# A change to a kernel

A Trainium2 kernel in Tile. Each change is traced through the code before it is run; then its result is given, and at the end why.

## The inputs

From the reference program:

~~~python
kernel_name = 'mk_decoder_postln_d2_seqx_r4_b2a90a'
~~~

The reference program's inputs, by name, type and shape:

~~~text
x: float32 [4, 512, 256]
ctx_1024: float32 [4, 64, 256]
mask_Bx1xSxS2_bf0: bool [4, 1, 512, 64]
L0_attn_W_qkv: float32 [256, 768]
L0_attn_b_qkv: float32 [768]
L0_attn_W_out: float32 [256, 256]
L0_attn_b_out: float32 [256]
L0_xattn_Wq: float32 [256, 256]
L0_xattn_bq: float32 [256]
L0_xattn_Wk: float32 [256, 256]
L0_xattn_bk: float32 [256]
L0_xattn_Wv: float32 [256, 256]
L0_xattn_bv: float32 [256]
L0_xattn_Wo: float32 [256, 256]
L0_xattn_bo: float32 [256]
L0_ffn_routing_W: float32 [8, 256]
L0_ffn_expert_bias: float32 [8]
L0_ffn_sW1: float32 [256, 128]
L0_ffn_sb1: float32 [128]
L0_ffn_sW2: float32 [128, 256]
L0_ffn_sb2: float32 [256]
L0_ffn_rW1: float32 [8, 256, 128]
L0_ffn_rb1: float32 [8, 128]
L0_ffn_rW2: float32 [8, 128, 256]
L0_ffn_rb2: float32 [8, 256]
L1_attn_W: float32 [768, 256]
L1_attn_b: float32 [768]
L1_xattn_q_w: float32 [256, 256]
L1_xattn_q_b: float32 [256]
L1_xattn_k_w: float32 [256, 256]
L1_xattn_k_b: float32 [256]
L1_xattn_v_w: float32 [256, 256]
L1_xattn_v_b: float32 [256]
L1_xattn_o_w: float32 [256, 256]
L1_xattn_o_b: float32 [256]
L1_ffn_w_router: float32 [256, 8]
L1_ffn_w1: float32 [8, 256, 512]
L1_ffn_w3: float32 [8, 256, 512]
L1_ffn_w2: float32 [8, 512, 256]
L1_ffn_sw1: float32 [256, 512]
L1_ffn_sw3: float32 [256, 512]
L1_ffn_sw2: float32 [512, 256]
~~~

## The kernel

This version passes the check below. Parts that the changes do not touch are left out, as marked.

~~~python
from contextlib import ExitStack
from itertools import cycle
import concourse.bass as bass
import concourse.tile as tile
from concourse import mybir
from concourse._compat import with_exitstack
from concourse.masks import make_identity
F32 = mybir.dt.float32
F32R = mybir.dt.float32r
BF16 = mybir.dt.bfloat16
U8 = mybir.dt.uint8
I32 = mybir.dt.int32
AF = mybir.ActivationFunctionType
ALU = mybir.AluOpType
AX = mybir.AxisListType
P = 128
B, S, D, H, DH = 4, 512, 256, 16, 16
SC = 64
NT = S // P
E0, H0 = 8, 128
E1, H1 = 8, 512
WIN = 64
EPS = 1e-5
NEG = -1e30
X0 = 0.45
LAG, WLEN, WN = 0.2, (1.0, 1.0, 0.6, 0.6), (26, 26, 17, 17)
ALIAS = {"x": "t"}
JT = (2 * B * S + E1 * (P - 1)) // P
STOP = None
@with_exitstack
def decoder_kernel(ctx: ExitStack, tc: tile.TileContext, a: dict, out: bass.AP):
    nc = tc.nc
    def bc(ap, axis, n):
        ap = ap.unsqueeze(axis)
        shape = list(ap.shape)
        shape[axis] = n
        return ap.to_broadcast(shape)
    cpool = ctx.enter_context(tc.tile_pool(name="const", bufs=1))
    act = ctx.enter_context(tc.tile_pool(name="acts", bufs=1))
    small = ctx.enter_context(tc.tile_pool(name="small", bufs=3))
    dram = ctx.enter_context(tc.tile_pool(name="dram", bufs=1, space=bass.MemoryType.DRAM))
    ps = {}
    def psum(name, **n_banks):
        if ps:
            ps["stack"].close()
        ps.update(n=n_banks, stack=ExitStack())
        ps["pool"] = ps["stack"].enter_context(
            tc.tile_pool(name=name, bufs=1, space=bass.MemoryType.PSUM, reuse_waits="tile")
        )
    def bank(name, dt=F32, tag="t"):
        tag = ALIAS.get(tag, tag) if "o" in ps["n"] else tag
        return ps["pool"].tile([P, 512], dt, tag=tag, name=name, bufs=ps["n"][tag])
    def banks(name, dt=F32):
        return ps["pool"].tile([P, 2, 512], dt, tag="s", name=name, bufs=ps["n"]["s"])
    ctx.callback(lambda: ps["stack"].close())
    psum("ps1", s=2, t=3, o=1)
    def load(name, pool=None, tag=None):
        t = (pool or cpool).tile(list(a[name].shape), F32, tag=tag or name, name=name + "_sb")
        nc.sync.dma_start(out=t, in_=a[name])
        return t
    def load_rows(name, pool=None, tag=None):
        t = (pool or cpool).tile(
            [P, a[name].shape[-1]], F32, tag=tag or name, name=name + "_sb"
        )
        nc.sync.dma_start(out=t, in_=a[name].partition_broadcast(P))
        return t
    def fl(ap):
        n = len(ap.shape) - 1
        if n == 1:
            return ap
        names = " ".join(f"a{i}" for i in range(n))
        return ap.rearrange(f"p {names} -> p ({names})")
    def slot(pool, tag, n, name):
        return pool.tile([P, 2, n], F32R, tag=tag, name=name)
    def staging(pool, tag, bufs):
        return lambda name: pool.tile([P, 1024], F32, tag=tag, name=name, bufs=bufs)
    def quarters(t):
        parts = cycle(t[:, i * 1024 : (i + 1) * 1024] for i in range(4))
        return lambda name: next(parts)
    def load_split(name, room, stage, off=0, eng="act"):
        shape = list(a[name].shape)
        n = 1
        for k in shape[1:]:
            n *= k
        src = a[name]
        if len(shape) > 2:
            names = " ".join(f"a{i}" for i in range(len(shape) - 1))
            src = src.rearrange(f"p {names} -> p ({names})")
        for o in range(0, n, 1024):
            m = min(1024, n - o)
            f = stage(f"{name}_f{o}")[:, :m]
            nc.sync.dma_start(out=f, in_=src[:, o : o + m])
            hi, lo = (room[:, i, off + o : off + o + m] for i in range(2))
            if eng == "act":
                nc.scalar.copy(hi, f)
            else:
                nc.vector.tensor_copy(hi, f)
            (nc.gpsimd if eng == "pool" else nc.vector).tensor_tensor(
                out=lo, in0=f, in1=hi.bitcast(F32), op=ALU.subtract
            )
        parts = [room[:, i, off : off + n] for i in range(2)]
        if len(shape) == 3:
            return tuple(v.rearrange("p (a b) -> p a b", a=shape[1]) for v in parts)
        if len(shape) == 4:
            return tuple(
                v.rearrange("p (a b c) -> p a b c", a=shape[1], b=shape[2]) for v in parts
            )
        return tuple(parts)
    def split(pool, shape, src, tag, name, bufs=2):
        hi = pool.tile(shape, F32R, tag=tag + "h", name=name + "h", bufs=bufs)
        lo = pool.tile(shape, F32R, tag=tag + "l", name=name + "l", bufs=bufs)
        nc.scalar.copy(hi, src)
        nc.vector.tensor_tensor(out=lo, in0=src, in1=hi.bitcast(F32), op=ALU.subtract)
        return hi, lo
    def mm3(o, terms, start=True, stop=True):
        n = len(terms)
        for i, ((lh, ll), (rh, rl)) in enumerate(terms):
            nc.tensor.matmul(o, lhsT=lh, rhs=rh, start=start and i == 0, stop=False)
            nc.tensor.matmul(o, lhsT=lh, rhs=rl, start=False, stop=False)
            nc.tensor.matmul(o, lhsT=ll, rhs=rh, start=False, stop=stop and i == n - 1)
    def part(hl, f):
        return f(hl[0]), f(hl[1])
    xs = [act.tile([P, NT, D], F32, tag=f"x{b}", name=f"x{b}") for b in range(B)]
    ident = cpool.tile([P, P], F32, tag="ident", name="ident")
    make_identity(nc, ident)
    ident_r = cpool.tile([P, P], F32R, tag="identr", name="identr")
    nc.vector.tensor_copy(ident_r, ident)
    ident_b = cpool.tile([P, P], BF16, tag="identb", name="identb")
    nc.vector.tensor_copy(ident_b, ident)
    tmp = xs[3][:, 0, :P]
    nc.gpsimd.memset(tmp, 0.0)
    nc.gpsimd.affine_select(
        out=tmp, in_=tmp, compare_op=ALU.is_ge, fill=NEG, base=0,
        pattern=[[-1, P]], channel_multiplier=1,
    )
    causal = cpool.tile([P, P], BF16, tag="causal", name="causal")
    nc.vector.tensor_copy(causal, tmp)
    wtmp = xs[3][:, 1, :SC]
    nc.gpsimd.memset(wtmp, 0.0)
    nc.gpsimd.affine_select(
        out=wtmp, in_=wtmp, compare_op=ALU.is_ge, fill=NEG, base=0,
        pattern=[[-1, SC]], channel_multiplier=1,
    )
    nc.gpsimd.affine_select(
        out=wtmp, in_=wtmp, compare_op=ALU.is_ge, fill=NEG, base=WIN,
        pattern=[[1, SC]], channel_multiplier=-1,
    )
    window = cpool.tile([P, 1, SC], BF16, tag="window", name="window")
    nc.vector.tensor_copy(window[:, 0], wtmp)
    zero_b = cpool.tile([P, P], BF16, tag="zerob", name="zerob")
    nc.vector.memset(zero_b, 0.0)
    own = cpool.tile([P, 8], F32, tag="own", name="own")
    nc.gpsimd.memset(own, 1.0)
    nc.gpsimd.affine_select(
        out=own, in_=own, compare_op=ALU.is_ge, fill=0.0, base=0,
        pattern=[[-DH, 8]], channel_multiplier=1,
    )
    nc.gpsimd.affine_select(
        out=own, in_=own, compare_op=ALU.is_ge, fill=0.0, base=DH - 1,
        pattern=[[DH, 8]], channel_multiplier=-1,
    )
    tri = cpool.tile([P, 8, 8], F32, tag="tri", name="tri")
    nc.gpsimd.memset(tri, 1.0)
    nc.gpsimd.affine_select(
        out=tri, in_=tri, compare_op=ALU.is_gt, fill=0.0, base=0,
        pattern=[[1, 8], [-1, 8]], channel_multiplier=0,
    )
    powc = cpool.tile([P, 2, 32], F32, tag="powc", name="powc")
    nc.gpsimd.memset(powc[:, 0], -0.5)
    nc.gpsimd.memset(powc[:, 1], 0.5)
    def transposed(b, pool, bias=None, q0=0, nq=NT, bufs=1, tag="t", name="x"):
        n = nq * P
        hi = pool.tile([P, 2, n], F32R, tag=f"{name}Th", name=f"{name}T{b}{q0}h", bufs=bufs)
        lo = pool.tile([P, 2, n], F32R, tag=f"{name}Tl", name=f"{name}T{b}{q0}l", bufs=bufs)
        per = min(2, 4 // nq)
        for c0 in range(0, 2, per):
            tp = bank(f"tp{name}{b}{q0}{c0}", tag=tag)
            cs = slice(c0, c0 + per)
            for c in range(c0, c0 + per):
                for q in range(nq):
                    o = (c - c0) * n + q * P
                    nc.tensor.transpose(
                        tp[:, o : o + P], xs[b][:, q0 + q, c * P : (c + 1) * P], ident
                    )
            tv = tp[:, : per * n].rearrange("p (c t) -> p c t", c=per)
            nc.scalar.copy(hi[:, cs], tv)
            nc.vector.tensor_tensor(
                out=lo[:, cs], in0=tv, in1=hi[:, cs].bitcast(F32), op=ALU.subtract
            )
        if bias is not None:
            x = xs[b][:, q0 : q0 + max(nq, 2)] if nq > 1 else xs[b]
            nc.gpsimd.tensor_tensor(out=x, in0=x, in1=bc(bias, 1, x.shape[1]), op=ALU.add)
        return hi, lo
    def layernorm(b, y, final=False, name="", qs=range(NT)):
        name = f"{name}{b}{qs[0]}"
        mv = small.tile([P, NT, 2], F32, tag="mv", name=f"mv{name}")
        for q in qs:
            st = small.tile([P, 6], F32, tag="st", name=f"st{name}{q}")
            nc.vector.bn_stats(out=st, in_=y[:, q])
            nc.vector.bn_aggr(out=mv[:, q, :], in_=st)
        rs = small.tile([P, NT], F32, tag="rs", name=f"rs{name}")
# ... lines 202 to 212 left out
    def residual(b, y):
        x = fl(xs[b]).rearrange("p (n k) -> p n k", n=2)
        nc.vector.tensor_tensor(out=x, in0=y, in1=x, op=ALU.add)
    def quarter(y, q):
        return y[:, q // 2, (q % 2) * D : (q % 2 + 1) * D]
    def top2(lg, n, name):
        g = w["wk"].tile([P, n, 8, 8], F32, tag="tk_g", name=f"tg{name}", bufs=1)
        e = w["wk"].tile([P, n, 8, 8], F32, tag="tk_e", name=f"te{name}", bufs=1)
        other, mine = bc(lg, 2, 8), bc(lg, 3, 8)
        nc.vector.tensor_tensor(out=g, in0=other, in1=mine, op=ALU.is_gt)
        nc.vector.tensor_tensor(out=e, in0=other, in1=mine, op=ALU.is_equal)
        nc.vector.tensor_tensor(out=e, in0=e, in1=bc(tri, 1, n), op=ALU.mult)
        nc.vector.tensor_add(g, g, e)
        m = small.tile([P, n, 8], F32, tag="tk_m", name=f"tm{name}", bufs=1)
        nc.vector.tensor_reduce(out=m, in_=g, op=ALU.add, axis=AX.X)
        nc.vector.tensor_scalar(out=m, in0=m, scalar1=2.0, scalar2=None, op0=ALU.is_lt)
        return m
    def router(b, xT, wr, name):
        p = bank(f"lg{name}{b}", tag="h")
        mm3(
            p[:8],
            [(part(wr, lambda v: v[:, kc, :]), part(xT, lambda v: v[:, kc, :])) for kc in range(2)],
        )
        t = w["wk"].tile([P, S], F32, tag="lgT", name=f"lgT{name}{b}")
        nc.scalar.copy(t[:8], p[:8])
        p = bank(f"lt{name}{b}", tag="h")
        for q in range(NT):
            nc.tensor.transpose(p[:, q * 8 : (q + 1) * 8], t[:8, q * P : (q + 1) * P], ident[:8, :8])
        return p[:, : NT * 8].rearrange("p (q e) -> p q e", q=NT)
    def run(g):
        for _ in g:
            pass
    def emit(*items):
        events = []
        for k, (t0, t1, g, n) in enumerate(items):
            for i in range(n):
                events.append((t0 + (t1 - t0) * i / n, k, i + 1 == n))
        for t, k, last in sorted(events):
            g = items[k][2]
            next(g, None)
            if last:
                run(g)
    def self_attention(pool, early, wts, prepare):
        wqkv, bqkv, wout, bout = wts
        st = []
        for n in range(2):
            t = early.tile([P, 8, 2, 64], F32R, tag=f"st{n}", name=f"st{n}", bufs=1)
            nc.gpsimd.memset(t.bitcast(F32), 0.0)
            if n:
                nc.gpsimd.memset(t[:, :, :, 32:34].bitcast(F32), 1.0)
            st.append(t)
        nms = []
        for i in range(2):
            nm = pool.tile([P, NT, 2, 64], F32R, tag=f"nm{i}", name=f"nm{i}", bufs=1)
            nc.gpsimd.memset(nm.bitcast(F32), 0.0)
            nms.append(nm)
        VW = DH + 1
        vas = []
        for i in range(2):
            va = pool.tile([P, 16, (NT - 1) * VW + 32], F32, tag=f"va{i}", name=f"va{i}", bufs=1)
            nc.gpsimd.memset(va, 0.0)
            for q in range(NT):
                nc.gpsimd.memset(va[:, :, q * VW + DH], 1.0)
            vas.append(va)
        scale = (2 * D) ** -0.5
        def project(b, pr, res):
            toks = slice(2 * pr * P, 2 * (pr + 1) * P)
            xf = early.tile([P, 2, 2 * P], F32, tag="xf", name=f"xf{b}{pr}")
            nc.sync.dma_start(out=xf, in_=a["xT"][:, b, :, toks])
            xT = split(early, [P, 2, 2 * P], xf, "x0", f"x0{b}{pr}", bufs=1)
            if pr == 0:
                nc.sync.dma_start(
# ... lines 285 to 287 left out
            vst = early.tile([P, 2, D], F32, tag="vst", name=f"vst{b}{pr}", bufs=1)
            fs = []
            pb = bank(f"pv{b}{pr}")
            for i in range(2):
                tok = slice(i * P, (i + 1) * P)
                pa = bank(f"pj{b}{pr}{i}")
                for o, w0, w1 in ((pa, 0, 512), (pb[:, i * D : (i + 1) * D], 512, 768)):
                    mm3(
                        o,
                        [
                            (
                                part(xT, lambda v: v[:, kc, tok]),
                                part(wqkv, lambda v: v[:, kc, w0:w1]),
                            )
# ... lines 302 to 304 left out
                f = early.tile([P, 2, H, DH], F32, tag="qkf", name=f"qkf{b}{pr}{i}", bufs=2)
                nc.vector.tensor_tensor(out=fl(f), in0=pa, in1=bqkv[:, :512], op=ALU.add)
                fs.append(f)
                yield
            nc.vector.tensor_tensor(
# ... lines 310 to 312 left out
            vd = dram.tile([2 * P, D], F32, tag="vd", name=f"vd{b}{pr}", bufs=2)
# ... lines 314 to 322 left out
            ts = [
                pool.tile([P, P, H], F32R, tag=f"T{n}", name=f"T{n}{b}{pr}", bufs=4)
                for n in range(2)
            ]
            for hc in range(2):
                cs = slice(8 * hc, 8 * hc + 8)
                for n in range(2):
# ... lines 330 to 348 left out
                    yield
            res["qk"].append([fl(t) for t in ts])
            if pr == 0:
                nc.gpsimd.tensor_tensor(out=xs[b], in0=xs[b], in1=bc(bout, 1, NT), op=ALU.add)
        def maxima(b, res, hl, pr):
            qT, kT = res["qk"][pr]
            h0 = hl * S
            m = small.tile([P, NT, 2], F32, tag="m", name=f"m{b}{pr}{hl}", bufs=4)
# ... lines 357 to 392 left out
        def products(b, res, hl, on):
# ... lines 394 to 396 left out
            for kbs in ((0,), (1,), (2, 3)):
# ... lines 398 to 400 left out
                for pr in range(2):
# ... lines 402 to 411 left out
                    pt = pool.tile([P, 2, S], F32, tag="p", name=f"p{b}{hl}{kbs[0]}{pr}", bufs=3)
                    nc.scalar.activation(pt[:, :, :n], sp[:, :, :n], AF.Exp, scale=scale)
                    for kb, o in zip(kbs, offs):
# ... lines 415 to 418 left out
                        )
                    pts.append(pt)
                for kb, o in zip(kbs, offs):
                    for q in range(NT):
# ... lines 423 to 432 left out
        def output(b, on):
            onv = on.rearrange("p (t c) -> p t c", c=H)
            ot = pool.tile([P, NT, H, DH], F32, tag="ot", name=f"ot{b}")
            for cg in range(4):
# ... lines 437 to 440 left out
                rz = small.tile([P, 4, NT], F32, tag="rz", name=f"rz{b}{cg}")
# ... lines 442 to 474 left out
        on = [None] * B
        def attend(b, hl):
            if hl == 0:
                on[b] = pool.tile([P, 4 * S], F32, tag="on", name=f"on{b}")
            yield from products(b, res[b], hl, on[b])
        def later(f, *args):
            yield from f(*args)
        emit(
            (0, 7, project(0, 0, res[0]), 7), (7, 14, project(0, 1, res[0]), 7),
            (7, 10, later(maxima, 0, res[0], 0, 0), 3), (14, 17, later(maxima, 0, res[0], 0, 1), 3),
        )
        items = [(0.1, 0.2, prepare(), 1)]
        for b in range(B):
            for hl in range(4):
                t = b + hl / 4
                items.append((t, t + 0.25, attend(b, hl), 3))
                if t:
                    for pr in range(2):
                        items.append(
                            (t - 0.25, t - 0.01, later(maxima, b, res[b], hl, pr), 3)
                        )
            if b:
                for pr in range(2):
                    items.append(
                        (b - 0.95 + 0.3 * pr, b - 0.6 + 0.3 * pr, project(b, pr, res[b]), 7)
                    )
                items.append((b, b + 0.25, later(lambda b: output(b, on[b]), b - 1), 6))
                if STOP != 0:
                    items.append((b + X0, b + X0 + 0.4, cross_attention(b - 1, 0), 18))
                    items.append((b + X0 + 0.4, b + X0 + 0.8, cross_attention(b - 1, 2), 18))
        emit(*items)
        return output(B - 1, on[B - 1])
    def context_keys(pool, b, c, k, name):
        kd = []
        for n in range(2):
            t = pool.tile([P, 8, SC], F32R, tag=f"kd{n}", name=f"kd{name}{n}{b}{c}")
            nc.gpsimd.tensor_tensor(
                out=t, in0=bc(k[n][:, c, b * SC : (b + 1) * SC].bitcast(F32), 1, 8),
                in1=bc(own, 2, SC), op=ALU.mult,
            )
            kd.append(fl(t))
        return kd
    def context_values(pool, ctxT, wv, bv, name):
        vds = []
        for b in range(B):
            vd = pool.tile([P, 8, 2, DH + 1], F32, tag=f"vd{b}", name=f"vd{name}{b}", bufs=1)
            nc.gpsimd.memset(vd, 0.0)
            vp = bank(f"cv{name}{b}", tag="x")
            for i in range(2):
# ... lines 524 to 538 left out
                )
            vds.append(vd)
        return vds
    def context_attention(pool, b, q0, nq, qT, vd, mask, wo, name):
# ... lines 543 to 546 left out
        sx = pool.tile([P, nq, 80], F32R, tag="sx", name=f"sx{b_}")
        nc.gpsimd.tensor_copy(sx[:, :, :SC], mask)
        oT = [
            pool.tile([P, 2, n], F32R, tag=f"xT{i}", name=f"oT{b_}{i}") for i in ("h", "l")
        ]
        for c in range(2):
            kd = context_keys(pool, b, c, w["k"], b_)
            nb = f"{b_}{c}"
            mx = small.tile([P, nq, 8], F32, tag=f"mx{nq}", name=f"mx{nb}", bufs=2)
# ... lines 556 to 575 left out
            mT = pool.tile([P, n], F32R, tag="mT", name=f"mT{nb}")
            nc.scalar.copy(mT[:80], tp[:80, :n])
            yield
            pT = pool.tile([P, 4, n], F32, tag="pT", name=f"pT{nb}")
            for j0 in range(0, 4, per):
                sp = bank(f"st{nb}{j0}", tag=tag)
                for k in range(per):
# ... lines 583 to 593 left out
                    )
                nc.scalar.activation(fl(pT[:, j0 : j0 + per]), sp, AF.Exp, scale=DH**-0.5)
                yield
            of = pool.tile([P, nq, P], F32, tag="of", name=f"of{nb}")
            op = bank(f"co{nb}", tag=tag)
            for q in range(nq):
                for j in range(4):
                    o = 34 * (4 * q + j)
                    nc.tensor.matmul(
                        op[:, o : o + 34], lhsT=pT[:, j, q * P : (q + 1) * P],
                        rhs=fl(vd[:, 4 * c + j]), start=True, stop=True,
                    )
            ov = op[:, : 4 * 34 * nq].rearrange("p (h e) -> p h e", e=DH + 1)
            z = small.tile([P, 8 * nq], F32, tag=f"z{nq}", name=f"z{nb}")
# ... lines 608 to 634 left out
    def cross_attention(b, q0, nq=2):
        pool = w["lw"]
        n = nq * P
        m8 = pool.tile([P, nq, SC], U8, tag="m8", name=f"m8{b}{q0}")
# ... lines 639 to 641 left out
        mask = pool.tile([P, nq, SC], BF16, tag="mask", name=f"mask{b}{q0}")
        nc.gpsimd.tensor_scalar_mul(mask, m8, NEG)
        xT = transposed(b, pool, w["bo0"], q0, nq, tag="x")
        yield
        qT = [pool.tile([P, 2, n], F32R, tag=f"q{i}", name=f"q{i}{b}{q0}") for i in ("h", "l")]
        p = bank(f"qp{b}{q0}", tag="x")
        for c in range(2):
            o = p[:, c * n : (c + 1) * n]
            cs = slice(c * P, (c + 1) * P)
            mm3(
                o,
                [
                    (part(w["wq0"], lambda v: v[:, kc, cs]), part(xT, lambda v: v[:, kc, :]))
                    for kc in range(2)
                ],
# ... lines 657 to 663 left out
        yield
        yield from context_attention(pool, b, q0, nq, qT, w["vd"][b], mask, w["wo0"], "a")
        layernorm(b, xs[b], name="xa", qs=range(q0, q0 + nq))
        yield
    def moe0(pool, mw, b, w):
        xT = transposed(b, pool, bufs=1, tag="h", name="e")
        yield
        lp = router(b, xT, w["wr0"], "a")
        lg = small.tile([P, NT, E0], F32, tag="lg", name=f"lg0{b}")
        nc.vector.tensor_tensor(out=lg, in0=lp, in1=bc(w["br0"], 1, NT), op=ALU.add)
        m = top2(lg, NT, f"a{b}")
        new = lambda n: small.tile([P, NT, E0], F32, tag="sp_" + n, name=f"sp{n}{b}", bufs=1)
# ... lines 676 to 696 left out
        cf = small.tile([P, NT, E0], F32, tag="cf", name=f"cf{b}", bufs=2)
# ... lines 698 to 702 left out
        cs = pool.tile([P, NT, 64], F32R, tag="cs", name=f"cs{b}", bufs=1)
# ... lines 704 to 712 left out
        cT = pool.tile([P, S], F32R, tag="cT", name=f"cT{b}", bufs=1)[:64]
# ... lines 714 to 726 left out
        def down(hT, e_):
            for q in range(NT):
                tok = slice(q * P, (q + 1) * P)
                mm3(
                    quarter(yp, q),
                    [(part(hT, lambda v: v[:, tok]), part(w["w2a"], lambda v: v[:, e_, :]))],
                    start=False, stop=e_ == E0 and q % 2 == 1,
                )
        prev = None
        for e_ in range(E0 + 1):
            hp = bank(f"h{b}{e_}", tag="h")
            mm3(
                hp,
                [
                    (part(w["w1a"], lambda v: v[:, kc, e_, :]), part(xT, lambda v: v[:, kc, :]))
                    for kc in range(2)
                ],
            )
            hf = pool.tile([P, S], F32, tag="hf", name=f"hf{b}{e_}", bufs=2)
# ... lines 746 to 750 left out
            hi = mw.tile([P, S], F32R, tag="hTh", name=f"hTh{b}{e_}", bufs=2)
            lo = mw.tile([P, S], F32R, tag="hTl", name=f"hTl{b}{e_}", bufs=2)
# ... lines 753 to 764 left out
    def query_softmax_attention(pool, wk, b, w):
        xT = transposed(b, wk, name="q", bufs=1)
        yield
        qk = []
        for n in range(2):
            hi = pool.tile([P, 2, S], F32R, tag=f"qk{n}h", name=f"qk{n}h{b}", bufs=1)
            lo = pool.tile([P, 2, S], F32R, tag=f"qk{n}l", name=f"qk{n}l{b}", bufs=1)
            for c in range(2):
# ... lines 773 to 775 left out
                mm3(
                    p,
                    [
                        (part(w["wqk1"], lambda v: v[:, kc, cs]), part(xT, lambda v: v[:, kc, :]))
                        for kc in range(2)
                    ],
# ... lines 782 to 788 left out
                yield
            qk.append((hi, lo))
        qT, kT = qk
        vh = pool.tile([P, NT, D], F32R, tag="v1h", name=f"v1h{b}", bufs=1)
        vl = pool.tile([P, NT, D], F32R, tag="v1l", name=f"v1l{b}", bufs=1)
        pr = pool.tile([P, 2, NT, S], F32R, tag="pr", name=f"pr{b}", bufs=1)
        ph, pl = pr[:, 0], pr[:, 1]
        for j in range(NT):
            tok = slice(j * P, (j + 1) * P)
            vp = bank(f"v1{b}{j}", tag="x")
            mm3(
                vp[:, :D],
                [
                    (part(xT, lambda v: v[:, kc, tok]), part(w["wv1"], lambda v: v[:, kc, :]))
                    for kc in range(2)
                ],
            )
            v = pool.tile([P, D], F32, tag="v1", name=f"v1{b}{j}", bufs=1)
# ... lines 807 to 815 left out
            mx = small.tile([P, 1], F32, tag="m1", name=f"m1{b}{j}")
            nc.vector.tensor_reduce(out=mx, in_=sp, op=ALU.max, axis=AX.X, negate=True)
            nc.vector.tensor_scalar_mul(mx, mx, 1.0 / D)
            z = small.tile([P, 1], F32, tag="z1", name=f"z1{b}{j}")
            pf = wk.tile([P, S], F32, tag="hf", name=f"pf{b}{j}", bufs=2)
# ... lines 821 to 844 left out
    def rotated(pool, p, bias, rope, which, name):
        t = pool.tile([P, 2, H, 2, 8], F32, tag="of", name=f"wx{name}")
        x, u = t[:, 0], t[:, 1]
        nc.vector.tensor_tensor(out=fl(x), in0=p, in1=bias, op=ALU.add)
        w = pool.tile([P, H, 2, 8], F32, tag="mT", name=f"ww{name}")
# ... lines 850 to 866 left out
    def window_attention(b):
        pool = w["lw"]
        xT = transposed(b, pool, w["bco"], nq=1, tag="x")
        yield
        p = bank(f"wq{b}", tag="x")
        mm3(
            p[:, :D],
            [
                (part(xT, lambda v: v[:, kc, :P]), part(w["cq"], lambda v: v[:, kc, :]))
                for kc in range(2)
            ],
        )
        tp = rotated(pool, p[:, :D], w["bcq"], w["rope"], 0, f"q{b}")
        qT = [pool.tile([P, 2, P], F32R, tag=f"q{i}", name=f"wq{i}{b}") for i in ("h", "l")]
        nc.scalar.copy(qT[0], tp)
        nc.vector.tensor_tensor(out=qT[1], in0=tp, in1=qT[0].bitcast(F32), op=ALU.subtract)
        yield
        yield from context_attention(pool, b, 0, 1, qT, w["vd"][b], window, w["co"], "b")
        layernorm(b, xs[b], name="wa")
        yield
    def gates(b, xT, w, m_all, cw_all):
        lg = small.tile([P, NT, E1], F32, tag="lg", name=f"lg1{b}")
        nc.vector.tensor_copy(lg, router(b, xT, w["wr1"], "b"))
        m = top2(lg, NT, f"b{b}")
        ts = slice(b * NT, (b + 1) * NT)
        nc.vector.tensor_copy(m_all[:, ts], m)
        mx = small.tile([P, NT], F32, tag="rmx", name=f"rmx{b}")
        nc.vector.tensor_reduce(out=mx, in_=lg, op=ALU.max, axis=AX.X)
        nc.vector.tensor_tensor(out=lg, in0=lg, in1=bc(mx, 2, E1), op=ALU.subtract)
        nc.scalar.activation(lg, lg, AF.Exp)
        cw = cw_all[:, ts]
        nc.vector.tensor_mul(cw, lg, m)
        nc.vector.tensor_reduce(out=mx, in_=cw, op=ALU.add, axis=AX.X)
        nc.vector.reciprocal(mx, mx)
        nc.vector.tensor_tensor(out=cw, in0=cw, in1=bc(mx, 2, E1), op=ALU.mult)
    def shared_expert(pool, b, xT, w):
        yp = banks(f"z{b}")
        for n in range(2):
            nc.tensor.matmul(yp[:, n], lhsT=ident_b, rhs=bc(zero_b, 1, 4), start=True, stop=False)
        def down(hT, fc):
            for q in range(NT):
                tok = slice(q * P, (q + 1) * P)
                mm3(
                    quarter(yp, q),
                    [(part(hT, lambda v: v[:, tok]), part(w["s2"], lambda v: v[:, fc, :]))],
                    start=False, stop=fc == 3 and q % 2 == 1,
                )
        prev = None
        for fc in range(4):
            fs = slice(fc * P, (fc + 1) * P)
            h1, h3 = bank(f"g1{b}{fc}", tag="h"), bank(f"g3{b}{fc}", tag="h")
            for o, n in ((h1, "s1"), (h3, "s3")):
                mm3(
                    o,
                    [
                        (part(w[n], lambda v: v[:, kc, fs]), part(xT, lambda v: v[:, kc, :]))
                        for kc in range(2)
                    ],
                )
            sg = pool.tile([P, S], F32, tag="hf", name=f"sg{b}{fc}", bufs=2)
            nc.scalar.activation(sg, h1, AF.Silu)
            nc.vector.tensor_tensor(out=sg, in0=h3, in1=sg, op=ALU.mult)
            hi = pool.tile([P, S], F32R, tag="hTh", name=f"gTh{b}{fc}", bufs=2)
            lo = pool.tile([P, S], F32R, tag="hTl", name=f"gTl{b}{fc}", bufs=2)
            nc.scalar.copy(hi, sg)
            nc.gpsimd.tensor_tensor(out=lo, in0=sg, in1=hi.bitcast(F32), op=ALU.subtract)
            yield
            if prev:
                down(*prev)
                yield
            prev = ((hi, lo), fc)
        down(*prev)
        yield
        residual(b, yp)
        nc.sync.dma_start(out=rows(acc, b), in_=xs[b])
        yield
    def dispatch(pool, wp, c, m, cw):
        n = B * NT
        keep = ("gs", "src", "dst", "eid")
        new = lambda shape, name, dt=F32: (wp if name in keep else pool).tile(
# ... lines 947 to 954 left out
        nc.tensor.matmul(pt[:, : n * E1], lhsT=c["before"], rhs=fl(mb), start=True, stop=True)
# ... lines 956 to 1020 left out
        for i in range(2):
            for half in range(2):
                ts = slice(8 * half, 8 * half + 8)
                ln = pool.tile([P, 8, P], F32R, tag="d_ln", name=f"d_ln{i}{half}", bufs=1)
                nc.vector.tensor_tensor(
                    out=ln, in0=bc(c["l128"], 1, 8), in1=bc(lf[:, i, ts], 2, P), op=ALU.is_equal
                )
                oh = pool.tile([P, 8, JT], F32, tag="d_oh", name=f"d_oh{i}{half}", bufs=1)
# ... lines 1029 to 1031 left out
                rv = pool.tile([P, 8, 4, JT], F32R, tag="d_rv", name=f"d_rv{i}{half}", bufs=1)
# ... lines 1033 to 1036 left out
                for u in range(8):
                    nc.tensor.matmul(
                        tab[:, : 4 * JT], lhsT=ln[:, u], rhs=fl(rv[:, u]),
                        start=i == 0 and half == 0 and u == 0, stop=i == 1 and half == 1 and u == 7,
                    )
# ... lines 1042 to 1059 left out
    def inc0(c, tot, new):
        t = new([B * NT, E1], "tot")
        nc.vector.tensor_copy(t, tot)
        return t
    def expert_tile(pool, j, xd, acc, src, dst, gs, eid, w):
# ... lines 1065 to 1069 left out
        xg = pool.tile([P, D], F32, tag="xg", name=f"xg{j}", bufs=3)
# ... lines 1071 to 1077 left out
        xt = pool.tile([P, 2, P], F32, tag="xt", name=f"xt{j}s", bufs=2)
# ... lines 1079 to 1086 left out
        sg = pool.tile([P, H1], F32, tag="esg", name=f"esg{j}", bufs=3)
        nc.scalar.activation(sg, hp[0], AF.Silu)
        nc.vector.tensor_tensor(out=sg, in0=hp[1], in1=sg, op=ALU.mult)
        yield
        ht = bank(f"ht{j}")
        for k in range(4):
            nc.tensor.transpose(ht[:, k * P : (k + 1) * P], sg[:, k * P : (k + 1) * P], ident)
        hT = pool.tile([P, 4, P], F32, tag="ehT", name=f"ehT{j}", bufs=2)
        nc.scalar.copy(fl(hT), ht)
        yield
        yp = bank(f"ey{j}")
        for k in range(4):
            nc.tensor.matmul(
                yp[:, :D], lhsT=hT[:, k], rhs=fl(own_w(w["e2"])[:, :, k]), start=k == 0, stop=k == 3
            )
        y = pool.tile([P, D], F32, tag="ye", name=f"ye{j}", bufs=2)
        nc.scalar.activation(y, yp[:, :D], AF.Copy, scale=gs[:, j : j + 1])
        nc.gpsimd.indirect_dma_start(
            out=acc, out_offset=bass.IndirectOffsetOnAxis(ap=dst[:, j : j + 1], axis=0),
            in_=y, in_offset=None, compute_op=ALU.add,
        )
        yield
    def dump():
        for b in range(B):
            nc.sync.dma_start(
                out=out[b * S : (b + 1) * S].rearrange("(q p) d -> p q d", p=P), in_=xs[b]
            )
    w = {}
    stacks = {}
    def open_pool(name, side):
        stacks[name] = ExitStack()
        return stacks[name].enter_context(
            tc.tile_pool(name=name, bufs=1, side=side, reuse_waits="tile")
        )
    def close(*names):
        for name in names:
            stacks.pop(name).close()
    def context_setup(wp, which):
        t = wp.tile([P, 2, 2, D], F32, tag="pT", name=f"ctx{which}")
        ctxT, wk = t[:, 0], t[:, 1]
        wv = wp.tile([P, 2, D], F32, tag="xTh", name=f"cwv{which}")
        rows = wp.tile([P, 2, D], F32, tag="qh", name=f"cb{which}")
        for v, n in ((ctxT, "ctxT"), (wk, ("wk0", "ck")[which]), (wv, ("wv0", "cv")[which])):
            nc.sync.dma_start(out=v, in_=a[n])
        bv, bk = rows[:, 0], rows[:, 1]
        nc.sync.dma_start(out=bv, in_=a[("bv0", "bcv")[which]].partition_broadcast(P))
        kh = wp.tile([P, 2, B * SC], F32R, tag="kh", name=f"kh{which}")
        kl = wp.tile([P, 2, B * SC], F32R, tag="kl", name=f"kl{which}")
        if which == 0:
            bk = load("bk0", wp)
            for c in range(2):
                kp = bank(f"kp{c}", tag="x")
                for kc in range(2):
                    nc.tensor.matmul(
                        kp[:, : B * SC], lhsT=wk[:, kc, c * P : (c + 1) * P], rhs=ctxT[:, kc, :],
                        start=kc == 0, stop=kc == 1,
                    )
                bc_ = bk[:, c : c + 1]
                nc.scalar.activation(kh[:, c, :], kp[:, : B * SC], AF.Identity, bias=bc_)
                nc.vector.scalar_tensor_tensor(
                    out=kl[:, c, :], in0=kp[:, : B * SC], scalar=bc_, in1=kh[:, c, :].bitcast(F32),
                    op0=ALU.add, op1=ALU.subtract,
                )
        else:
            nc.sync.dma_start(out=bk, in_=a["bck"].partition_broadcast(P))
            for i in range(2):
                p = bank(f"wk{i}", tag="x")
                for kc in range(2):
                    nc.tensor.matmul(
                        p[:, :D], lhsT=ctxT[:, kc, i * P : (i + 1) * P], rhs=wk[:, kc, :],
                        start=kc == 0, stop=kc == 1,
                    )
                tp = rotated(wp, p[:, :D], bk, w["rope"], 1, f"k{i}")
                ks = slice(i * P, (i + 1) * P)
                nc.scalar.copy(kh[:, :, ks], tp)
                nc.vector.tensor_tensor(
                    out=kl[:, :, ks], in0=tp, in1=kh[:, :, ks].bitcast(F32), op=ALU.subtract
                )
        w["k"] = (kh, kl)
        w["vd"] = context_values(wp, ctxT, wv, bv, "ab"[which])
    def output_biases(pool, stage, f):
        b2 = pool.tile([P, D], F32R, tag="b2", name="b2")
        one = load("first", stage)
        nc.sync.dma_start(out=f[:64, :D], in_=a["b2"])
        h = stage.tile([P, D], F32R, tag="v1", name="b2_h")
        nc.scalar.copy(h[:64], f[:64, :D])
        nc.vector.tensor_tensor(
            out=f[:64, D : 2 * D], in0=f[:64, :D], in1=h[:64].bitcast(F32), op=ALU.subtract
        )
        nc.vector.tensor_tensor(
            out=f[:64, 2 * D : 3 * D], in0=h[:64].bitcast(F32), in1=f[:64, D : 2 * D], op=ALU.subtract
        )
        nc.vector.scalar_tensor_tensor(
            out=b2[:64], in0=f[:64, 2 * D : 3 * D], scalar=one[:64], in1=f[:64, D : 2 * D],
            op0=ALU.mult, op1=ALU.add,
        )
        return b2
    lw = w["lw"] = open_pool("lw", "left")
    early = open_pool("p1b", "right")
    pool = open_pool("p1a", "right")
    wqkv = load_split("wqkv", slot(early, "wqkv", 1536, "wqkv"), staging(pool, "p", 3))
    bqkv = load_rows("bqkv", early)
    wout = load_split("wout", slot(pool, "wout", 512, "wout"), staging(pool, "p", 3))
    bout = load_rows("bout", early)
    def prepare():
        context_setup(lw, 0)
        for n in ("wq0", "wo0"):
            w[n] = load_split(n, slot(lw, n[:2], 512, n), staging(lw, "pT", 1))
        w["bq0"], w["bo0"] = load("bq0", lw), load_rows("bo0", lw, tag="bo")
        w["sel"] = lw.tile([P, 4 * P], F32R, tag="sel", name="sel")
        f = lw.tile([P, 1024], F32, tag="pT", name="sel_f")[:, : 4 * P]
        nc.sync.dma_start(out=f, in_=a["sel"])
        nc.scalar.copy(w["sel"], f)
        yield
    last = self_attention(pool, early, (wqkv, bqkv, wout, bout), prepare)
    psum("ps2", t=2, h=2, x=2, s=1)
    run(last)
    close("p1a", "p1b")
    if STOP == 0:
        close("lw")
        return dump()
    if STOP == 1:
        run(cross_attention(B - 1, 0))
        run(cross_attention(B - 1, 2))
        close("lw")
        return dump()
    mw = open_pool("mw", "right")
    wk = w["wk"] = open_pool("wk", "right")
    big = wk.tile([P, 4096], F32, tag="pr", name="stage1")
    stage = quarters(big)
    w["w1a"] = load_split("w1a", slot(mw, "w1", 2304, "w1a"), stage)
    w["w2a"] = load_split("w2a", slot(mw, "w2", 2304, "w2a"), stage)
    w["wr0"] = load_split("wr0", slot(mw, "wr", 16, "wr0"), stage)
    w["br0"] = load_rows("br0", mw)
    w["b1a"], w["b2"] = load("b1a", mw), output_biases(mw, wk, stage("b2_f"))
    w["sel2"] = wk.tile([P, 9], F32R, tag="sel2", name="sel2")
    f = stage("sel2_f")[:, :9]
    nc.sync.dma_start(out=f, in_=a["sel2"])
    nc.scalar.copy(w["sel2"], f)
    w["wqk1"] = load_split("wqk1", slot(wk, "wqk1", 1024, "wqk1"), stage)
    w["wv1"] = load_split("wv1", slot(wk, "wv1", 512, "wv1"), stage)
    w["bqk1"], w["bv1"] = load("bqk1", wk), load_rows("bv1", wk)
    def moe(b):
        yield from moe0(wk, wk, b, w)
    def query(b):
        yield from query_softmax_attention(wk, wk, b, w)
    items = [(0.0, 0.5, cross_attention(B - 1, 0), 18), (0.5, 1.0, cross_attention(B - 1, 2), 18)]
    if STOP == 2:
        emit(*items, *((b, b + 1, moe(b), 22) for b in range(B)))
        close("wk", "mw", "lw")
        return dump()
    c = {n: load(n, mw) for n in ("k16", "j", "t16", "lane1", "spare", "l128")}
    m_all = mw.tile([P, B * NT, E1], F32, tag="m_all", name="m_all")
    cw_all = mw.tile([P, B * NT, E1], F32, tag="cw_all", name="cw_all")
    xd = dram.tile([B * S, D], F32, tag="xd", name="xd")
    acc = dram.tile([B * S + P, D], F32, tag="acc", name="acc")
    rows = lambda t, b: t[b * S : (b + 1) * S].rearrange("(q p) d -> p q d", p=P)
    zero = wk.tile([P, S], F32, tag="hf", name="zero", bufs=2)[:, :D]
    nc.gpsimd.memset(zero, 0.0)
    nc.sync.dma_start(out=acc[B * S :], in_=zero)
    def prepare_rest():
        w["bco"], w["bcq"] = load_rows("bco", lw, tag="bo"), load_rows("bcq", lw)
        w["rope"] = load("rope", lw)
        context_setup(lw, 1)
        stage = staging(lw, "pT", 1)
        w["cq"] = load_split("cq", slot(lw, "wq", 512, "cq"), stage)
        w["co"] = load_split("co", slot(lw, "wo", 512, "co"), stage)
        w["wr1"] = load_split("wr1", slot(mw, "wr", 16, "wr1"), stage)
        r1, r2 = slot(mw, "w1", 2304, "s13"), slot(mw, "w2", 2304, "s2")
        for n, r, o in (("s1", r1, 0), ("s3", r1, 1024), ("s2", r2, 0)):
            w[n] = load_split(n, r, stage, off=o, eng="pool")
        yield
    def after_attention(b):
        yield from window_attention(b)
        if STOP is None:
            nc.sync.dma_start(out=rows(xd, b), in_=xs[b])
            xT = transposed(b, wk, bufs=1, tag="h", name="e")
            yield
            gates(b, xT, w, m_all, cw_all)
            yield
            if b < 2:
                yield from shared_expert(wk, b, xT, w)
    items += [(b, b + 1, moe(b), 22) for b in range(B)]
    items += [(b + 1 + LAG, b + 2 + LAG, query(b), 14) for b in range(B)]
    if STOP == 3:
        emit(*items)
        close("wk", "mw", "lw")
        return dump()
    items.append((4.0, 4.1, prepare_rest(), 1))
    times = (4.2, 5.2, 5.7, 6.2, 6.7)
    items += [(times[b], times[b] + WLEN[b], after_attention(b), WN[b]) for b in range(B)]
    emit(*items)
    close("wk", "mw") if STOP == 4 else close("wk")
    close("lw")
    if STOP == 4:
        return dump()
    psum("ps4", s=1, t=4, h=2)
    hk = open_pool("hk", "right")
    ew = open_pool("ew", "left")
    cb = {}
    bf = hk.tile([P, S], F32, tag="hf", name="before_f", bufs=2)[:, :P]
    nc.sync.dma_start(out=bf, in_=a["before"])
    c["before"] = hk.tile([P, P], BF16, tag="beforeb", name="before_b")
    nc.vector.tensor_copy(c["before"], bf)
    c["ones"] = hk.tile([P, P], BF16, tag="onesb", name="ones_b")
    nc.vector.memset(c["ones"], 1.0)
    src, dst, gs, eid = dispatch(hk, mw, c, m_all, cw_all)
    for n, shape in (("e1", [P, E1, 2, H1]), ("e3", [P, E1, 2, H1]), ("e2", [P, E1, 4, D])):
        w[n] = ew.tile(shape, F32, tag=n, name=n)
        for e in range(E1):
            nc.sync.dma_start(out=w[n][:, e], in_=a["g" + n[1]][e])
    for b in range(2, B):
        run(shared_expert(hk, b, transposed(b, hk, tag="h", name="e"), w))
    close("hk")
    psum("ps5", t=4, h=4)
    tk = open_pool("tk", "right")
    stages = [expert_tile(tk, j, xd, acc, src, dst, gs, eid, w) for j in range(JT)]
    for j in range(JT + 2):
        for d in range(3):
            if 0 <= j - d < JT:
                next(stages[j - d])
    for b in range(B):
        r = tk.tile([P, NT, D], F32, tag="rf", name=f"rf{b}", bufs=2)
        nc.sync.dma_start(out=r, in_=rows(acc, b))
        layernorm(b, r, final=True, name="fin")
    close("tk", "mw", "ew")
def _layouts(i):
    import numpy as np
    i = {k: np.asarray(v) for k, v in i.items()}
    f = np.float32
    def rows(w):
        return w.reshape(2, P, -1).transpose(1, 0, 2)
    o = {}
    x = i["x"].reshape(B * S, D)
    o["x"] = x
    o["xT"] = x.reshape(B, S, 2, P).transpose(3, 0, 2, 1)
    n = "L0_attn_"
    o["wqkv"] = i[n + "W_qkv"].reshape(2, P, H, 3, DH).transpose(1, 0, 3, 2, 4).reshape(P, 2, 3 * D)
    o["bqkv"] = i[n + "b_qkv"].reshape(H, 3, DH).transpose(1, 0, 2).reshape(1, 3 * D)
    o["wout"] = rows(i[n + "W_out"])
    o["bout"] = i[n + "b_out"][None]
    o["ctxT"] = i["ctx_1024"].reshape(B * SC, 2, P).transpose(2, 1, 0)
    o["mask"] = i["mask_Bx1xSxS2_bf0"].reshape(B, S, SC)
    n = "L0_xattn_"
    for c in "qkvo":
        o[f"w{c}0"] = rows(i[f"{n}W{c}"].T)
    for c in "qk":
        o[f"b{c}0"] = i[f"{n}b{c}"].reshape(2, P).T
    for c in "vo":
        o[f"b{c}0"] = i[f"{n}b{c}"][None]
    n = "L0_ffn_"
    o["wr0"] = rows(i[n + "routing_W"].T)
    o["br0"] = i[n + "expert_bias"][None]
    w1 = np.concatenate([i[n + "rW1"], i[n + "sW1"][None]])
    o["w1a"] = w1.reshape(E0 + 1, 2, P, H0).transpose(2, 1, 0, 3)
    o["b1a"] = np.concatenate([i[n + "rb1"], i[n + "sb1"][None]]).T
    o["w2a"] = np.concatenate([i[n + "rW2"], i[n + "sW2"][None]]).transpose(1, 0, 2)
    b2 = np.concatenate([i[n + "rb2"]] * 3 + [i[n + "sb2"][None]] * 2)
    o["b2"] = np.concatenate([b2, np.zeros((64 - len(b2), D), f)])
    first = np.ones((64, 1), f)
    first[16:24] = first[25:26] = 0
    o["first"] = first
    sel, sel2 = np.zeros((P, 4, P), f), np.zeros((P, 9), f)
    for h in range(8):
        cols = slice(h % 2 * SC, (h % 2 + 1) * SC)
        sel[:SC, h // 2, cols] = np.eye(SC)
        sel[[SC + h, SC + 8 + h], h // 2, cols] = 1
    for e in range(E0):
        sel2[[e, E0 + e], e] = 1
    sel2[24:26, E0] = 1
    o["sel"], o["sel2"] = sel.reshape(P, -1), sel2
    w, bias = i["L1_attn_W"].T, i["L1_attn_b"]
    o["wqk1"] = rows(w[:, : 2 * D])
    o["bqk1"] = bias[: 2 * D].reshape(4, P).T
    o["wv1"] = rows(w[:, 2 * D :])
    o["bv1"] = bias[None, 2 * D :]
    n = "L1_xattn_"
    for c in "qkvo":
        o["c" + c] = rows(i[f"{n}{c}_w"].T)
        o["bc" + c] = i[f"{n}{c}_b"][None]
    half = DH // 2
    freqs = (f(1.0) / f(10000.0) ** (np.arange(half, dtype=f) / f(half))).astype(f)
    ang = np.arange(P, dtype=f)[:, None] * freqs[None, :]
    cs = np.stack([np.cos(ang), np.sin(ang)], 1).astype(f)
    o["rope"] = np.stack([cs, np.concatenate([cs[:SC], cs[:SC]])], 1)
    n = "L1_ffn_"
    o["wr1"] = rows(i[n + "w_router"])
    for c in "13":
        o["g" + c] = i[f"{n}w{c}"].reshape(E1, 2, P, H1).transpose(0, 2, 1, 3)
        o["s" + c] = rows(i[f"{n}sw{c}"])
    o["g2"] = i[n + "w2"].reshape(E1, 4, P, D).transpose(0, 2, 1, 3)
    o["s2"] = i[n + "sw2"].reshape(4, P, D).transpose(1, 0, 2)
    lane = np.arange(P, dtype=f)
    row = lambda v: np.broadcast_to(np.asarray(v, f), (P, len(v)))
    o["k16"] = row(np.arange(16) * P)
    o["t16"] = row(np.arange(B * NT))
    o["j"] = row(np.arange(JT))
    o["l128"] = row(lane)
    o["lane1"] = lane[:, None] + 1
    o["spare"] = lane[:, None] + (B * S + 1)
    o["before"] = (lane[:, None] < lane[None, :]).astype(f)
    return {k: np.ascontiguousarray(v) for k, v in o.items()}
def kernel(**inputs):
    import concourse.bacc as bacc
    import numpy as np
    from concourse.bass_utils import run_bass_kernel_spmd
    nc = bacc.Bacc("TRN2", target_bir_lowering=False, num_devices=1)
    arrays, aps = {}, {}
    for name, v in _layouts(inputs).items():
        arrays[f"in_{name}"] = v
        aps[name] = nc.dram_tensor(
            f"in_{name}", v.shape, mybir.dt.from_np(v.dtype), kind="ExternalInput"
        ).ap()
    out = nc.dram_tensor("out_0", (B * S, D), F32, kind="ExternalOutput").ap()
    with tile.TileContext(nc, schedule_with_timeline_sim=True) as tc:
        decoder_kernel(tc, aps, out)
    r = run_bass_kernel_spmd(nc, [arrays], core_ids=[0])
    return np.asarray(r.results[0]["out_0"]).reshape(B, S, D)
~~~

## The check

Each version is built for the chip and then run in the instruction-level simulator with its race detector on. The run must end, and the outputs must be finite and agree with the reference within bounds. A version can fail by a data race, a semaphore race, a deadlock, NaN or inf, wrong values, a read of memory that it has not written, or a refusal by the build. The simulator fills memory that was never written with NaN and refuses most reads of bytes that still belong to an earlier tile. Tile gives a tile its slot at its first write; tiles of one tag take their slots in the order in which the code first writes them, while other ready work may be reordered; a deadlock over slots is found when the kernel is built. The race detector takes semaphore waits and drains, with what follows from them, as order. Queue order serves between TensorE's matmuls and transposes, except in the row-tile case below; on another engine it does not order a compute instruction's write after an earlier compute instruction's read, whatever the distance. It also counts as data races, when nothing orders them, two engines on one PSUM bank and 32-partition quadrant, reads included; two matmuls from different row tiles of one tiling mode into one bank and quadrant; and two Pool instructions in which different Q7 cores both read or both write the same 16 partitions, the cores being counted from each operand's start partition. A wait on an engine's compute instruction covers its earlier compute instructions. Most reads of SBUF or PSUM bytes last written under another tensor's name are refused, padding included.

## Change 1, to the kernel above

~~~diff
--- before.py
+++ after.py
@@ -23,7 +23,9 @@
 EPS = 1e-5
 NEG = -1e30
 X0 = 0.45
-LAG, WLEN, WN = 0.2, (1.0, 1.0, 0.6, 0.6), (26, 26, 17, 17)
+LAG, WLEN = 0.2, (1.0, 1.0, 1.0, 0.6)
+TP, WT = 1.05, (2.3, 3.3, 4.3, 5.3)
+SH = ((0, 4.3, 0.5), (1, 5.3, 0.6))
 ALIAS = {"x": "t"}
 JT = (2 * B * S + E1 * (P - 1)) // P
 STOP = None
@@ -1251,7 +1253,10 @@
         stage = staging(lw, "pT", 1)
         w["cq"] = load_split("cq", slot(lw, "wq", 512, "cq"), stage)
         w["co"] = load_split("co", slot(lw, "wo", 512, "co"), stage)
-        w["wr1"] = load_split("wr1", slot(mw, "wr", 16, "wr1"), stage)
+        w["wr1"] = load_split("wr1", slot(mw, "wr1", 16, "wr1"), stage)
+        yield
+    def prepare_shared():
+        stage = staging(lw, "pT", 1)
         r1, r2 = slot(mw, "w1", 2304, "s13"), slot(mw, "w2", 2304, "s2")
         for n, r, o in (("s1", r1, 0), ("s3", r1, 1024), ("s2", r2, 0)):
             w[n] = load_split(n, r, stage, off=o, eng="pool")
@@ -1260,21 +1265,22 @@
         yield from window_attention(b)
         if STOP is None:
             nc.sync.dma_start(out=rows(xd, b), in_=xs[b])
-            xT = transposed(b, wk, bufs=1, tag="h", name="e")
+            xT = transposed(b, wk, bufs=1, tag="h", name="g")
             yield
             gates(b, xT, w, m_all, cw_all)
             yield
-            if b < 2:
-                yield from shared_expert(wk, b, xT, w)
+    def shared(b):
+        yield from shared_expert(wk, b, transposed(b, wk, bufs=1, tag="h", name="e"), w)
     items += [(b, b + 1, moe(b), 22) for b in range(B)]
     items += [(b + 1 + LAG, b + 2 + LAG, query(b), 14) for b in range(B)]
     if STOP == 3:
         emit(*items)
         close("wk", "mw", "lw")
         return dump()
-    items.append((4.0, 4.1, prepare_rest(), 1))
-    times = (4.2, 5.2, 5.7, 6.2, 6.7)
-    items += [(times[b], times[b] + WLEN[b], after_attention(b), WN[b]) for b in range(B)]
+    items.append((TP, TP + 0.1, prepare_rest(), 1))
+    items.append((4.01, 4.02, prepare_shared(), 1))
+    items += [(WT[b], WT[b] + WLEN[b], after_attention(b), 17) for b in range(B)]
+    items += [(t, t + ln, shared(b), 9) for b, t, ln in SH]
     emit(*items)
     close("wk", "mw") if STOP == 4 else close("wk")
     close("lw")
~~~

### Trace

1. The hunks, in order.
 - Constants: `WLEN` becomes (1.0, 1.0, 1.0, 0.6). `WN` goes. `TP`, `WT` and `SH` come in.
 - `prepare_rest`: `wr1` moves to its own tag `"wr1"` in `mw`. The `s13`/`s2` loads (tags `w1`, `w2`, staged in `lw` tag `pT`) move to `prepare_shared`.
 - `after_attention`: its `transposed` takes `name="g"`, which gives new `wk` tags `gTh`, `gTl`. `shared_expert` becomes its own generator with tags `eTh`, `eTl`.
 - Items: `prepare_rest` at 1.05, `prepare_shared` at 4.01, `after_attention(b)` at 2.3/3.3/4.3/5.3 with 17 events, `shared(0)` at 4.3, `shared(1)` at 5.3 with 9 events.

2. Does `prepare_rest` at 1.05 overwrite context state still needed by layer 0? The last cross attention item is `(0.5, 1.0, ..., 18)`. Its last event is 0.5 + 0.5*17/18 = 0.972, and `if last: run(g)` exhausts it. The replaced `w["k"]`, `w["vd"]` and the reused `lw` tags `wq`, `wo`, `bo`, `kh`, `pT` therefore have no later cross attention reader in code order. The first query event is 1.2, so the `x` banks used in `context_setup` are also not taken amid a query. This closes.

3. Would `wr1` loaded at 1.05 destroy `wr0`, which moe(2) and moe(3) still read? Under the old tag `wr` with one slot it would have to wait for moe(3). The diff gives it `slot(mw, "wr1", 16, "wr1")`, a fresh 128-byte place. `wr0` keeps `wr`, so the question closes with that line.

4. Data order on `xs[b]`. query(b) spans b+1.2 to b+2.2, with its last event at b+1.2+13/14 = b+2.129. `after_attention(b)` starts at 2.3 for b=0, 3.3 for b=1, 4.3 for b=2 and 5.3 for b=3, always 0.17 later. moe(b) ended earlier still, at b+0.955. Every batch sees moe, then query, then window, as before.

5. Shared expert after window. `after_attention(0)` ends at 2.3+16/17 = 3.241, and `shared(0)` starts at 4.3. `after_attention(1)` ends at 4.241, and `shared(1)` starts at 5.3. The copy `rows(xd, b)` from `xs[b]` is traced before `residual(b, yp)` writes `xs[b]`, so Tile records the write after the read. Batches 2 and 3 still run in `for b in range(2, B)` after the emit. All four `acc` row blocks get written.

6. Are `w["s1"]`, `w["s3"]`, `w["s2"]` set before use? `prepare_shared` runs at 4.01, before 4.3, and the body of `shared(b)`, its `transposed` call included, runs only from the first `next`. Is `w1`/`w2` still in use by moe(3)? Its last event is 3+21/22 = 3.955, before 4.01, so the new tiles wait for the old ones in `mw` and no moe access is traced after them. The load total is unchanged: 1024+1024 fits 2304, and s2 is 1024.

7. `prepare_shared` falls inside window(1): events 3.3 + i/17 give 4.006 at i=12 and 4.065 at i=13. Both use `lw` tag `pT` with one slot. `pT` in `context_attention` is written, then `yield`, then read by the `lhsT=pT[...]` matmuls, so a staging tile may be requested while `pT` is live. Is that a cycle? The staging tile waits for the release of `pT`, whose remaining accessors are window(1)'s activations and matmuls. Those read `vd`, `kd`, `mT` and `sel`, none made by `prepare_shared`.

8. Continuing step 7 in the other direction: the staging tiles drain through `hi`/`lo` in `w1`, which wait for moe(3). A later `pT` of window(2) waits for the staging tiles. moe(3) lies wholly before 4.01 in code, so none of its tiles queues behind a tile requested after that. The chain is window(2), staging, moe(3), with no return edge. Unready work does not block ready work of its engine before scheduling, and with no return edge this costs time only. It also holds if the interruption falls outside `pT`'s life.

9. The transposed input for `gates`. moe holds `eTh`/`eTl` until its last expert's matmuls (`xT` is read by every expert), and now a window stage runs beside moe(2) and moe(3). Sharing one `eTh` slot would be the danger. The new name `"g"` gives separate tags. `gTh` is held from `transposed` to `router`, and consecutive `after_attention` items do not overlap (3.241 < 3.3, 4.241 < 4.3, 5.241 < 5.3). `shared(0)` takes `eTh` at 4.3, after moe(3).

10. Name clash: the new tiles are `gT00h`, while the shared expert tiles are `gTh00` with tag `hTh`. They are distinct.

11. One-slot tags now shared with a live moe: `tk_g`, `tk_e`, `lgT` are each used inside one call without a yield. `tk_m` leaves `top2`. `gates` finishes with `m` before yielding. moe0's use of `m` is partly in left-out lines. moe's later work reads nothing of `gates`. `lg` has 3 slots.

12. PSUM `ps2` is t=2, h=2, x=2, s=1 (two banks), eight in all, unchanged. `s`: moe(3) holds it to 3.955, `shared(0)` takes it 4.3 to 4.8, `shared(1)` from 5.3. Whether query takes `s` is in left-out lines. Its last events (up to 5.129 for query(3)) fall after shared(0)'s last (4.3+0.5*8/9 = 4.744) and before 5.3. The passing order had query(3) beside shared(0), and that pressure is reduced here.

13. Tag `h`: `router` writes and reads each bank without a yield, and `transposed` likewise. `shared_expert` asks for `h1` and `h3`, and both are consumed before its yield. `x` in the window: printed uses are consumed before the yield, and left-out ones in `context_attention` cannot be closed. Its overlap with query existed before.

14. Space. Growth is `gTh`+`gTl` 2*4096 = 8192, plus 128 for `wr1`.
 - `const` 2464; `acts` 16384.
 - Printed `lw` tags: pT, x, q, k, kd 20480; vd 4352; wq/wo 8192; the rest about 8336; sum about 41360.
 - `mw`: 36864 + 128 + 1024 + 1024 + about 872 = about 39912.
 - `wk`: pr 16384, wqk1 8192, wv1 4096, e 8192, q 8192, qk 16384, v1h/l 8192, hf 4096, hT 8192, top2 2048, lgT 2048, cs/cT 3072, v1 and biases about 2100; sum about 91200.
 - `small` about 2500.
 The total is about 193800 before and 202100 after, against about 208 KiB = 212992 usable, the figure in the Trainium skill's SBUF page. Roughly 10 KiB is left for unseen tags. The `ew` phase gains only 128 bytes.

15. Engine legality: no new operand kind. `eng="pool"` subtracts SBUF operands starting at partition 0, and window copies stay as they were. All semaphores are Tile's, so moved code keeps its ordering through tracked accesses.

16. Weighing. No certain fault appears. The riskiest new access is `prepare_shared`'s use of `pT` inside window(1), closed by moe(3)'s last event at 3.955 and by the window reading none of its results. Residual doubt is the left-out bank tags and the tighter SBUF. The forecast is that it passes.

Verdict before the run: it passes the check (chance of passing: 80 in 100).

### Result

The version passed the check.

## Why change 1 passed

A near version deadlocked:

~~~text
DeadlockException: Deadlock detected!
Tile sxb20_7893 (needed by I-7894, InstTensorCopy from kernel.py::550) is waiting for a slot of tag 'sx' of pool 'lw' (bufs=1); all of that tag's slots are held by sxb10_7199.
Tile z0_7795 (needed by I-7796, InstMatmult from kernel.py::907) is waiting for a slot of tag 's' of pool 'ps2' (bufs=1); all of that tag's slots are held by y3_6929.
Tile eT00h_6953 (needed by I-6960, InstTensorCopy from kernel.py::188) is waiting for a slot of tag 'eTh' of pool 'wk' (bufs=1); all of that tag's slots are held by eT30h_6809.
[cut]
~~~

From that version to this one:

~~~diff
--- before.py
+++ after.py
@@ -1266,5 +1266,5 @@
         if STOP is None:
             nc.sync.dma_start(out=rows(xd, b), in_=xs[b])
-            xT = w["xT", b] = transposed(b, wk, bufs=1, tag="h", name="e")
+            xT = transposed(b, wk, bufs=1, tag="h", name="g")
             yield
             gates(b, xT, w, m_all, cw_all)
~~~

The weak place is the window stage overlapping moe(3). `after_attention(0)` has its last event at 2.3 + 16/17 = 3.241, while moe(3) runs from 3.0 to 3.955 and holds one `xT` across all nine experts. The passing line is `xT = transposed(b, wk, bufs=1, tag="h", name="g")`, so batch 0 fills `gTh`/`gTl`, not moe's `eTh`/`eTl`.

The near version used `name="e"`. Its message says `eT00h_6953` waits for `eTh`, held by `eT30h_6809`, which is moe(3)'s tile. The waiting instruction is a copy, likely `nc.scalar.copy(hi[:, cs], tv)`. With nq=4, `per` is 1, so that call takes two banks of tag `h`, and `ps2` has h=2. Those banks drain only through `hi`. moe(3) needs later `h` banks for `hp = bank(f"h{b}{e_}", tag="h")` before it releases `eT30h`. The `h` half of the cycle is likely: it comes from the code, and the printed part of the message does not name it. `z0` waiting for `s` behind `y3` agrees with an unfinished moe(3).

The deciding rule comes from the check's text and the code: slots of one tag go in the order of first writes, and a one-slot tag is held until its tile's last access. `shared(b)` keeps `name="e"` but starts at 4.3, after moe(3)'s last event.

On a chip. No chip run of this version is shown, and a pass in the simulator leaves that open.

The trace in hindsight. The forecast was right. Step 9 decided it: it names one shared `eTh` slot as the danger and closes it with the name `"g"`. It does not work out the return path through the two `h` banks. Step 13's "writes and reads each bank without a yield" is true but closes nothing, since the near version has no yield there either and deadlocked; the drain needs a free destination slot. Step 16 ranks `pT` riskiest, while the near run points to `eTh`. One claim is false: step 12 says that the pressure of query(3) beside shared(0) "is reduced here". query(3) still runs from 4.2 to 5.129, and shared(0)'s events at 4.3 to 4.744 now lie wholly inside that span, with window(2) beside both. In the old order the shared part of `after_attention(0)` came near the end of its 4.2 to 5.2 span. The slip did not affect the forecast. Step 8's "this costs time only" was a guess about the builder. Steps 7, 11, 12 and 13 lean partly on left-out lines of `context_attention`, moe and query. The result settles for this version the doubts over `pT`, `s`, `x` and SBUF space.

To carry over. When a stage is moved to overlap another, check each one-slot tag they share, and whether draining the PSUM banks the moved stage takes needs a slot whose holder still needs banks of that same tag.
